# Start-up of the first token block split by tile over two DMA queues and two PSUM banks, with semaphore counts rebased, some ACT and DVE work reordered, and the final output slot accumulated in one half-bank

A Trainium2 kernel in raw Bass, reviewed for correctness before it was run.

## The reference

~~~python
import numpy as np
import jax
import jax.numpy as jnp
def _softmax(x, axis=-1):
    return jax.nn.softmax(x, axis=axis)
def _gelu(x):
    return jax.nn.gelu(x, approximate=True)
def _silu(x):
    return jax.nn.silu(x)
def _sigmoid(x):
    return jax.nn.sigmoid(x)
def _layernorm(x, axis=-1, eps=1e-05):
    m = jnp.mean(x, axis=axis, keepdims=True)
    v = jnp.var(x, axis=axis, keepdims=True)
    return (x - m) / jnp.sqrt(v + eps)
def _scatter_add(tgt, idx, src, axis=0):
    return tgt.at[idx].add(src)
def _segment_sum(src, seg, n):
    return jax.ops.segment_sum(src, seg, n)
kernel_name = 'mk_seq_preln_d1_jaxref_r4_61c83c'
def setup_inputs(seed: int=0):
    np.random.seed(seed)
    _w = jnp.asarray
    def _L0_attn_setup():
        import jax, jax.numpy as jnp
        import numpy as np
        D_MODEL = 256
        N_HEADS = 16
        D_HEAD = D_MODEL // N_HEADS
        B, T = (2, 512)
        EPS = 1e-05
        key = jax.random.key(seed)
        ks = jax.random.split(key, 5)
        s = 1.0 / np.sqrt(D_MODEL)
        return {'x': jax.random.normal(ks[0], (B, T, D_MODEL), dtype=jnp.float32), 'W_q': jax.random.normal(ks[1], (D_MODEL, D_MODEL), dtype=jnp.float32) * s, 'W_k': jax.random.normal(ks[2], (D_MODEL, D_MODEL), dtype=jnp.float32) * s, 'W_v': jax.random.normal(ks[3], (D_MODEL, D_MODEL), dtype=jnp.float32) * s, 'W_o': jax.random.normal(ks[4], (D_MODEL, D_MODEL), dtype=jnp.float32) * s, 'gn_weight': jnp.ones((D_MODEL,), dtype=jnp.float32), 'gn_bias': jnp.zeros((D_MODEL,), dtype=jnp.float32)}
    _L0_attn_in = _L0_attn_setup()
    def _L0_ffn_setup():
        import jax, jax.numpy as jnp
        import numpy as np
        E = 8
        TOPK = 2
        PRIME = 11
        HASH_OFF = 7919
        N_SHARED = 1
        key = jax.random.key(seed)
        ks = jax.random.split(key, 8)
        B, T, C, Hs, Hr = (4, 2048, 256, 512, 256)
        sc = lambda k, shape, fan: jax.random.normal(k, shape, jnp.float32) * fan ** (-0.5)
        return {'x': jax.random.normal(ks[0], (B, T, C), jnp.float32), 't_emb': jax.random.normal(ks[1], (B, C), jnp.float32), 'sw1': sc(ks[2], (C, Hs), C), 'sb1': jnp.zeros((Hs,), jnp.float32), 'sw3': sc(ks[3], (C, Hs), C), 'sb3': jnp.zeros((Hs,), jnp.float32), 'sw2': sc(ks[4], (Hs, C), Hs), 'sb2': jnp.zeros((C,), jnp.float32), 'w1': sc(ks[5], (E, C, Hr), C), 'b1': jnp.zeros((E, Hr), jnp.float32), 'w2': sc(ks[6], (E, Hr, C), Hr), 'b2': jnp.zeros((E, C), jnp.float32)}
    _L0_ffn_in = _L0_ffn_setup()
    _d = {'L0_attn_x': _L0_attn_in['x'], 'L0_attn_W_q': _L0_attn_in['W_q'], 'L0_attn_W_k': _L0_attn_in['W_k'], 'L0_attn_W_v': _L0_attn_in['W_v'], 'L0_attn_W_o': _L0_attn_in['W_o'], 'L0_attn_gn_weight': _L0_attn_in['gn_weight'], 'L0_attn_gn_bias': _L0_attn_in['gn_bias'], 'L0_ffn_t_emb': _L0_ffn_in['t_emb'], 'L0_ffn_sw1': _L0_ffn_in['sw1'], 'L0_ffn_sb1': _L0_ffn_in['sb1'], 'L0_ffn_sw3': _L0_ffn_in['sw3'], 'L0_ffn_sb3': _L0_ffn_in['sb3'], 'L0_ffn_sw2': _L0_ffn_in['sw2'], 'L0_ffn_sb2': _L0_ffn_in['sb2'], 'L0_ffn_w1': _L0_ffn_in['w1'], 'L0_ffn_b1': _L0_ffn_in['b1'], 'L0_ffn_w2': _L0_ffn_in['w2'], 'L0_ffn_b2': _L0_ffn_in['b2']}
    _x0 = _d['L0_attn_x']
    _d['L0_attn_x'] = jax.random.normal(jax.random.fold_in(jax.random.key(seed), 1), (4, 1024, 256), dtype=_x0.dtype)
    del _x0
    return _d
def reference(L0_attn_x, L0_attn_W_q, L0_attn_W_k, L0_attn_W_v, L0_attn_W_o, L0_attn_gn_weight, L0_attn_gn_bias, L0_ffn_t_emb, L0_ffn_sw1, L0_ffn_sb1, L0_ffn_sw3, L0_ffn_sb3, L0_ffn_sw2, L0_ffn_sb2, L0_ffn_w1, L0_ffn_b1, L0_ffn_w2, L0_ffn_b2):
    def _L0_attn_ref(x, W_q, W_k, W_v, W_o, gn_weight, gn_bias):
        import jax, jax.numpy as jnp
        import numpy as np
        D_MODEL = 256
        N_HEADS = 16
        D_HEAD = D_MODEL // N_HEADS
        B, T = (2, 512)
        EPS = 1e-05
        b, t, dm = x.shape
        h, dh = (N_HEADS, D_HEAD)
        gammas = 1.0 - 2.0 ** (-5.0 - jnp.arange(h, dtype=jnp.float32))
        q = (x @ W_q.T).reshape(b, t, h, dh)
        k = (x @ W_k.T).reshape(b, t, h, dh)
        v = (x @ W_v.T).reshape(b, t, h, dh)
        idx = jnp.arange(t)
        diff = idx[:, None] - idx[None, :]
        pow_ = jnp.maximum(diff, 0).astype(jnp.float32)
        decay = jnp.where(diff >= 0, gammas[:, None, None] ** pow_, 0.0)
        scale = jnp.sqrt(jnp.float32(dh))
        attn = jnp.einsum('bihd,bjhd->bhij', q, k) * decay[None] / scale
        y = jnp.einsum('bhij,bjhd->bihd', attn, v)
        mean = y.mean(axis=(1, 3), keepdims=True)
        var = y.var(axis=(1, 3), keepdims=True)
        yn = (y - mean) / jnp.sqrt(var + EPS)
        yn = yn.reshape(b, t, dm) * gn_weight + gn_bias
        return yn @ W_o.T
    def _L0_ffn_ref(x, t_emb, sw1, sb1, sw3, sb3, sw2, sb2, w1, b1, w2, b2):
        import jax, jax.numpy as jnp
        import numpy as np
        E = 8
        TOPK = 2
        PRIME = 11
        HASH_OFF = 7919
        N_SHARED = 1
        B, T, C = x.shape
        N = B * T
        xf = x.reshape(N, C)
        shared = jax.nn.silu(xf @ sw1 + sb1) * (xf @ sw3 + sb3) @ sw2 + sb2
        tok = jnp.arange(N)
        out = jnp.zeros((N, C), x.dtype)
        for k in range(TOPK):
            exp_ids = (tok * PRIME + k * HASH_OFF) % E
            sort_idx = jnp.argsort(exp_ids)
            xs = xf[sort_idx].reshape(E, N // E, C)
            h = jax.nn.gelu(jnp.einsum('enc,ech->enh', xs, w1) + b1[:, None, :], approximate=False)
            y = jnp.einsum('enh,ehc->enc', h, w2) + b2[:, None, :]
            out = out.at[sort_idx].add(y.reshape(N, C))
        out = out / TOPK
        return ((shared + out) / (N_SHARED + 1)).reshape(B, T, C)
    x = L0_attn_x
    x = x + _L0_attn_ref(_layernorm(x, axis=-1), L0_attn_W_q, L0_attn_W_k, L0_attn_W_v, L0_attn_W_o, L0_attn_gn_weight, L0_attn_gn_bias)
    x = x + _L0_ffn_ref(_layernorm(x, axis=-1), L0_ffn_t_emb, L0_ffn_sw1, L0_ffn_sb1, L0_ffn_sw3, L0_ffn_sb3, L0_ffn_sw2, L0_ffn_sb2, L0_ffn_w1, L0_ffn_b1, L0_ffn_w2, L0_ffn_b2)
    return x
_drawn_inputs = setup_inputs
def setup_inputs(seed=0):
    import zlib
    import numpy as np
    out = dict(_drawn_inputs(seed))
    spreads = {'L0_attn_gn_weight': (1.0, 0.2),
     'L0_attn_gn_bias': (0.0, 0.1),
     'L0_ffn_sb1': (0.0, 0.375),
     'L0_ffn_sb3': (0.0, 0.393),
     'L0_ffn_sb2': (0.0, 0.1),
     'L0_ffn_b1': (0.0, 0.503),
     'L0_ffn_b2': (0.0, 0.341)}
    factors = {}
    for name, (base, spread) in spreads.items():
        noise = np.random.default_rng([zlib.crc32(name.encode()), seed]).standard_normal(out[name].shape)
        drawn = base * np.exp(spread * noise) if base else spread * noise
        out[name] = jnp.asarray(drawn.astype(out[name].dtype))
    for name, factor in factors.items():
        out[name] = (out[name] * factor).astype(out[name].dtype)
    return out
~~~

## The kernel before

This version passed the check below.

Parts that the change does not touch are left out, as marked.

~~~python
import itertools
from contextlib import ExitStack
import concourse.bass as bass
from concourse import mybir
F32 = mybir.dt.float32
F32R = mybir.dt.float32r
ALU = mybir.AluOpType
ACT = mybir.ActivationFunctionType
P = 128
NBATCH, T, D = 4, 1024, 256
CB = D // P
NH, DH = 16, 16
EPS = 1e-5
SUPER = 256
NSUP = T // SUPER
PARTS = NBATCH * NSUP
TILES = SUPER // P
CH = 64
CPS = SUPER // CH
CPB = T // CH
GROUPS = NH * DH // P
PAIRS = 4
NE = 8
HS, HR = 512, 256
MS, MR = HS // P, HR // P
HALF = T // 2
WARM_UP = (5, 2)
ORDER = [NE - 1] + list(range(NE - 1))
HIGH_STEPS = (0, 1, 2, 3, 4, 6, 7, 8, 10, 11, 12)
LOAD_STEPS = (0, 1, 2, 3, 4, 5, 6, 7, 9)
LN2_GATES, BIAS_GATES = (1, 2, 3, 4), (5, 6)
LOW_STEPS = (2, 3, 4, 6, 7, 8, 10, 11, 12, 14, 15)
MASK_COLS = dict(ident=(0, P), blockmask=(P, 2 * P), headmean=(2 * P, 3 * P), causal=(3 * P, 3 * P + CH),
                  parity=(3 * P + CH, 3 * P + CH + 2), fade=(3 * P + CH + 2, 3 * P + CH + 4))
MASK_W = 3 * P + CH + 4
class SplitWeight:
    def __init__(self, nc, ctx, name, shape, lo_first=False):
        if not lo_first:
            self.hi = ctx.enter_context(nc.sbuf_tensor(name + "_hi", shape, F32R))
        with nc.sbuf_tensor(name + "_raw", shape, F32) as self.raw:
            pass
        self.lo = ctx.enter_context(nc.sbuf_tensor(name + "_lo", shape, F32R))
        if lo_first:
            self.hi = ctx.enter_context(nc.sbuf_tensor(name + "_hi", shape, F32R))
# ... lines 45 to 47 left out
class JoinedWeight:
    def __init__(self, nc, ctx, name, shape):
        p, n, *rest = shape
        with ExitStack() as at:
            at.enter_context(nc.sbuf_tensor(name + "_before", shape, F32))
            self.raw = at.enter_context(nc.sbuf_tensor(name + "_raw", shape, F32))
        self.both = ctx.enter_context(nc.sbuf_tensor(name + "_both", [p, 2 * n, *rest], F32R))
        self.hi, self.lo = self.both[:, 0:n], self.both[:, n:2 * n]
def moe_retention(nc, xa, xs, wattn, gnw, gnb, sw1, sw3, sw2, w1, w2, sb1, sb3, b1, sb2, b2, decay, masks, out):
    bias_dram = nc.dram_tensor("bias_scratch", [NE, D], F32).ap()
    x1_dram = nc.dram_tensor("x1_scratch", [NBATCH, P, NE * D], F32).ap()
    last = NBATCH - 1
    with ExitStack() as ctx:
        def sem(name):
            return ctx.enter_context(nc.semaphore(name))
        banks = [ctx.enter_context(nc.psum_tensor(f"bank{i}", [P, 512], F32)) for i in range(8)]
        p_bank, y_bank = banks[0:4], banks[4]
        a_bank, b_bank, c_bank = banks[5:8]
        last_out_bank = (c_bank, p_bank[2], y_bank, p_bank[3])
        h1_bank, h3_bank = (a_bank, p_bank[0]), (b_bank, p_bank[1])
        t2_bank = (b_bank, a_bank, p_bank[0], p_bank[1])
        e_bank, o_bank = (p_bank[2], p_bank[3], a_bank, b_bank), (y_bank, c_bank)
        def sb(name, shape, dt=F32, stack=ctx):
            return stack.enter_context(nc.sbuf_tensor(name, shape, dt))
        sw1_split = SplitWeight(nc, ctx, "sw1", [P, CB, HS])
        sw3_split = SplitWeight(nc, ctx, "sw3", [P, CB, HS])
        sw2_split = JoinedWeight(nc, ctx, "sw2", [P, MS, D])
        msk = sb("msk", [P, MASK_W])
# ... lines 76 to 98 left out
        with ExitStack() as phase1:
# ... lines 100 to 114 left out
            for i in range(2):
                yhi[i] = sb_1(f"yhi{i}", [P, GROUPS, NE, P], F32R)
                if i:
                    with nc.sbuf_tensor("slot_scratch", [P, 3, D], F32) as slot_scratch:
# ... lines 119 to 139 left out
        def const(name):
            return msk[:, slice(*MASK_COLS[name])]
        def slots_of_y():
            return y_bank[:].rearrange("p (g n s) -> p g s n", g=GROUPS, s=NE)
        def expert_buffer(e):
            return 3 if e == NE - 1 else e % 3
        ident, headmean, causal, parity, fade = (const(n) for n in ("ident", "headmean", "causal", "parity", "fade"))
        x_landed = [sem(f"x_landed{i}") for i in range(NSUP)]
        w_landed = [sem(f"w{n}_landed") for n in "qkvo"]
        dec_landed, msk_landed, gn_landed = sem("dec_landed"), sem("msk_landed"), sem("gn_landed")
        xres_landed = [sem(f"xres{j}_landed") for j in range(4)]
        x1_stored = [sem(f"x1{j}_stored") for j in range(4)]
        whi_ready, wlo_ready, v_cleared, kexp_cleared, half_set = (
            sem(n) for n in ("whi_ready", "wlo_ready", "v_cleared", "kexp_cleared", "half_set"))
        dve_passed, pool_passed = sem("dve_passed"), sem("pool_passed")
        ln_stats, ln_aggr, ln_var, ln_rstd, xn_ready = (sem(n) for n in ("ln_stats", "ln_aggr", "ln_var", "ln_rstd", "xn_ready"))
        t_done, xhi_ready, xlo_ready = sem("t_done"), sem("xhi_ready"), sem("xlo_ready")
        q_done, k_done, v_done, kt_done = (sem(n) for n in ("q_done", "k_done", "v_done", "kt_done"))
        qT_ready, kT_ready, keo_ready, v_copied, kexp_copied = (
# ... lines 159 to 183 left out
                return (sw1_split, sw3_split)[i], slice(0, CB)
            if i == 6:
                return sw2_split, slice(0, MS)
            w, n = (w1_split, i - 2) if i < 6 else (w2_split, i - 7)
            return w, slice(2 * n, 2 * n + 2)
        @block.sync
        def _(sp):
            def load_x(h):
                if h >= NSUP:
                    sp.wait_ge(t_done, h - NSUP + 1)
                sp.dma_start(xin[h % NSUP][:], xa[h]).then_inc(x_landed[h % NSUP], 16)
            def load_ffn(i, half):
                w, at = ffn_piece(i)
                n = (at.stop - at.start) // 2
                at = slice(at.start + n * half, at.start + n * (half + 1))
                src = (sw1, sw3, w1, w1, w1, w1, sw2, w2, w2, w2, w2)[i]
                sp.dma_start(w.raw[:, at], src[:, at]).then_inc(ffn_landed[i], 16)
            def slots_of(x, j):
                return x.rearrange("p (s d) -> p s d", s=NE)[:, 2 * j:2 * j + 2, :]
# ... lines 203 to 210 left out
                at = slice(2 * j, 2 * j + 2)
                sp.dma_start(slot_bias[:, at, :], bias_dram[at].partition_broadcast(P)).then_inc(slots_landed, 16)
            def store(b, first, end):
                sp.wait_ge(o_ready, b * NE + end)
                at = slice(first, end)
                sp.dma_start(out[b].rearrange("p (s d) -> p s d", s=NE)[:, at, :], xr[:, at, :]).then_inc(stored, 16)
            def load_xl(b, half):
                at = slice(4 * half, 4 * half + 4)
                sp.dma_start(xl[:, at, :], x1_dram[b].rearrange("p (s d) -> p s d", s=NE)[:, at, :]).then_inc(xl_landed[half], 16)
            load_x(0)
            sp.dma_start(msk[:], masks).then_inc(msk_landed, 16)
            load_x(1)
            sp.dma_start(dec[:], decay).then_inc(dec_landed, 16)
            load_x(2)
            load_x(3)
            sp.dma_start(gn_w[:], gnw).then_inc(gn_landed, 16)
            sp.dma_start(gn_b[:], gnb).then_inc(gn_landed, 16)
            load_x(4)
            load_ffn(0, 0)
            load_ffn(0, 1)
            load_x(5)
            load_ffn(1, 0)
# ... lines 233 to 236 left out
            sp.dma_start(bias_in[:, 2, :], sb2.partition_broadcast(NE)).then_inc(bias_landed, 16)
            sp.dma_start(wo_raw[:], wattn[:, 3]).then_inc(w_landed[3], 16)
            for dst, src in ((s1b, sb1), (s3b, sb3), (r1b, b1)):
                sp.dma_start(dst[:], src).then_inc(c2_landed, 16)
            def step(h):
# ... lines 242 to 262 left out
                if h == 3:
                    sp.wait_ge(bias_part, 4)
                    sp.dma_start(bias_dram, bias_in[:, 0, :]).then_inc(bias_stored, 16)
                if h == 10:
                    sp.wait_ge(bias_stored, 16)
                if h in (10, 14):
                    load_slot_bias((h - 10) // 2)
                    load_slot_bias((h - 10) // 2 + 1)
                if h + 3 <= PARTS:
                    sp.wait_ge(t_done, h + 3)
                if h + 6 < PARTS:
                    load_x(h + 6)
                if h == 11:
                    load_xl(0, 0)
                if h == 13:
                    load_xl(0, 1)
            for h in range(PARTS):
                step(h)
            sp.dma_start(xr[:], x1_dram[0]).then_inc(xr_landed, 16)
            for j in (2, 3):
                store_x1(last - 1, j)
# ... lines 284 to 292 left out
            for b in range(last):
# ... lines 294 to 299 left out
                sp.wait_ge(stored, (b + 1) * 32)
                sp.dma_start(xr[:], x1_dram[b + 1]).then_inc(xr_landed, 16)
            store(last, 0, 4)
            store(last, 4, 7)
# ... lines 304 to 306 left out
        def _(pe):
            def split_product(o, w, x, first=True, last=True):
                n = len(w)
                for c in range(n):
# ... lines 311 to 313 left out
                return mm
            def wide_product(o, x, w):
                n = len(w)
                for c in range(n):
                    hi, lo = x[c]
                    nc.tensor.matmul(o.rearrange("p (k d) -> p k d", k=2), hi, w[c], start=c == 0, stop=c == n - 1, skip_group_check=True)
                    mm = nc.tensor.matmul(o[:, 0:D], lo, w[c][:, 0, :], start=False, stop=c == n - 1, skip_group_check=True)
                return mm
            def transpose_x(h):
                pe.wait_ge(xn_ready, h + 1)
                if h:
                    pe.wait_ge(qT_ready, h)
                for c in range(CB):
                    for t in range(TILES):
                        mm = nc.tensor.transpose(b_bank[:, c * SUPER + t * P:c * SUPER + (t + 1) * P],
                                                 xin[h % NSUP][:, t, c * P:(c + 1) * P], ident)
                mm.then_inc(t_done, 1)
            def project_v(h):
                if h == 0:
                    pe.wait_ge(wlo_ready, 3)
                else:
                    pe.wait_ge(s_ready, h)
                for t in range(TILES):
                    w = [(xhi[:, c, t * P:(t + 1) * P], xlo[:, c, t * P:(t + 1) * P]) for c in range(CB)]
                    mm = split_product(a_bank[:, t * D:(t + 1) * D], w, [(wqkv_split.hi[:, 2, c, :], wqkv_split.lo[:, 2, c, :]) for c in range(CB)])
                mm.then_inc(v_done, 1)
            def project_channels(bank, i, done):
                x = [(xhi[:, c, :], xlo[:, c, :]) for c in range(CB)]
                for g in range(GROUPS):
                    w = [(wqkv_split.hi[:, i, c, g * P:(g + 1) * P], wqkv_split.lo[:, i, c, g * P:(g + 1) * P]) for c in range(CB)]
                    mm = split_product(bank[:, g * SUPER:(g + 1) * SUPER], w, x)
                mm.then_inc(done, 1)
            def project_k(h):
                pe.wait_ge(xlo_ready, h + 1)
                if h == 0:
                    pe.wait_ge(wlo_ready, 1)
                else:
                    pe.wait_ge(kexp_copied, h)
                project_channels(c_bank, 1, k_done)
            def project_q(h):
                if h == 0:
                    pe.wait_ge(wlo_ready, 2)
                project_channels(b_bank, 0, q_done)
            def k_by_tokens(h):
                pe.wait_ge(kT_ready, h + 1)
                for t in range(TILES):
                    for g in range(GROUPS):
                        o = (t * GROUPS + g) * P
                        mm = nc.tensor.transpose(c_bank[:, o:o + P], kT[:, g, t * P:(t + 1) * P], ident)
                mm.then_inc(kt_done, 1)
            def scores(h):
                pe.wait_ge(keo_ready, h + 1)
                pe.wait_ge(qT_ready, h + 1)
                b, s = h // NSUP, h % NSUP
                if b and s == 1:
# ... lines 369 to 493 left out
            def shared(b, i):
# ... lines 495 to 500 left out
                for w13, bank, done, read in ((sw1_split, h1_bank, h1_done, sil_ready), (sw3_split, h3_bank, h3_done, gf_ready)):
                    if i >= 2:
                        pe.wait_ge(read, b * 8 + (i - 1))
                    w = [(w13.hi[:, c, m * P:(m + 1) * P], w13.lo[:, c, m * P:(m + 1) * P]) for c in range(CB)]
                    split_product(bank[m % 2][:], w, x).then_inc(done, 1)
            def expert(b, q):
                e = ORDER[q]
# ... lines 508 to 513 left out
                for m in range(MR):
                    w = [(w1_split.hi[:, e, c, m * P:(m + 1) * P], w1_split.lo[:, e, c, m * P:(m + 1) * P]) for c in range(CB)]
                    mm = split_product(e_bank[q % 4][:, m * 2 * P:(m + 1) * 2 * P], w, x)
                mm.then_inc(e_done, 1)
            def slot(b, s):
                if s in (0, 4):
                    pe.wait_ge(glo_ready, b * 8 + (s + 4))
                if s >= 2:
                    pe.wait_ge(o_ready, b * NE + (s - 1))
                half, at = s // 4, slice(s % 4 * P, (s % 4 + 1) * P)
                g = [(ghi[half][:, m, at], glo[half][:, m, at]) for m in range(MS)]
                w = [sw2_split.both[:, m::MS, :] for m in range(MS)]
                if s == 0:
                    pe.wait_ge(elo_ready, b * NE + 2)
                elif s < NE - 1:
                    pe.wait_ge(elo_ready, b * NE + (s + 2))
                for e, part in (((s - 1) % NE, 1), (s, 0)):
                    k = expert_buffer(e)
                    g += [(ehi[k][:, m, part * P:(part + 1) * P], elo[k][:, m, part * P:(part + 1) * P]) for m in range(MR)]
                    w += [w2_split.both[:, e::NE, m, :] for m in range(MR)]
                wide_product(o_bank[s % 2][:], g, w).then_inc(slot_done, 1)
            def experts(b):
                for q in range(3):
                    expert(b, q)
                for q in range(3, NE):
                    expert(b, q)
                    slot(b, q - 3)
                for i in range(NE - 3, NE):
                    slot(b, i)
            pe.wait_ge(v_cleared, 1)
            zeros = vexp[0][:].rearrange("p c h e -> p (c h e)")
            def warm_up(n):
                for _ in range(n):
                    nc.tensor.matmul(c_bank[:, 0:2 * P], zeros[:, 0:P], zeros[:, 0:2 * P], start=True, stop=True)
            warm_up(WARM_UP[0])
            pe.wait_ge(msk_landed, 16)
            transpose_x(0)
            warm_up(WARM_UP[1])
            project_k(0)
            project_q(0)
            project_v(0)
            k_by_tokens(0)
            transpose_x(1)
            scores(0)
            for h in range(PARTS):
                step(h)
# ... lines 560 to 576 left out
            pe.wait_ge(ffn_lo, 11)
            with pe.Fori(0, last) as b:
                experts(b)
                for i in range(2 * MS):
                    shared(b + 1, i)
            experts(last)
        @block.scalar
        def _(act):
            def high_x(h):
                act.wait_ge(t_done, h + 1)
                nc.scalar.activation(xhi[:].rearrange("p c t -> p (c t)"), b_bank[:], ACT.Copy).then_inc(xhi_ready, 1)
            def by_heads(dst, bank):
                src = bank[:].rearrange("p (t r h e) -> p t r h e", t=TILES, h=2, e=DH)
                dst = dst[:].rearrange("p (t f) r (h e) -> p t f r h e", f=2, h=2)
                for f in range(2):
                    for h2 in range(2):
                        cp = nc.scalar.activation(dst[64 * h2:64 * h2 + 64, :, f, :, h2, :],
                                                  src[64 * f:64 * f + 64, :, :, h2, :], ACT.Copy)
                return cp
            def copy_v(h):
                act.wait_ge(v_done, h + 1)
                by_heads(vexp[h % 2], a_bank).then_inc(v_copied, 1)
            def copy_k(h):
                act.wait_ge(kt_done, h + 1)
                by_heads(kexp, c_bank).then_inc(kexp_copied, 1)
            def spread_k(h):
                act.wait_ge(kT_ready, h + 1)
                for odd in range(2):
                    cp = nc.scalar.activation(keo[:, :, :, odd, :], kT[:].rearrange("p g (c j) -> p c g j", c=CPS), ACT.Copy,
                                              scale=parity[:, odd:odd + 1])
                cp.then_inc(keo_ready, 1)
            def high_y(h):
                b, s = h // NSUP, h % NSUP
                act.wait_ge(y_done, h + 1)
                if b > 1:
                    act.wait_ge(o_done, (b - 1) * 4)
                n = SUPER // NE
                nc.scalar.activation(yhi[b % 2][:, :, :, s * n:(s + 1) * n], slots_of_y(), ACT.Copy).then_inc(yhi_ready, 1)
            def high_wo(b):
                act.wait_ge(gn_a, b + 1)
                if b == 0:
                    act.wait_ge(w_landed[3], 16)
                if b:
                    act.wait_ge(o_done, b * 4)
                for c in range(CB):
                    hi = nc.scalar.activation(wo_hi[:, c, :], wo_raw[:, c, :], ACT.Copy, scale=y_a[:, c:c + 1])
                hi.then_inc(wohi_ready, 1)
            def copy_bias(b, bank):
                act.wait_ge(ob_done, b + 1)
                nc.scalar.activation(o_bias[:], bank[:, 0:D], ACT.Copy).then_inc(ob_copied, 1)
            def high_ffn(i):
                w, at = ffn_piece(i)
                act.wait_ge(ffn_landed[i], 32)
                if i >= 6:
                    nc.scalar.activation(w.raw[:, at], w.raw[:, at], ACT.Copy, scale=0.5 if i == 6 else 0.25).then_inc(ffn_scaled, 1)
                    act.wait_ge(ffn_scaled, i - 5)
                nc.scalar.activation(w.hi[:, at], w.raw[:, at], ACT.Copy).then_inc(ffn_hi, 1)
            def step(h):
                b, s = h // NSUP, h % NSUP
                if b and s == 1:
                    high_wo(b - 1)
                if h + 1 < PARTS:
                    spread_k(h + 1)
                else:
                    for j in range(4):
                        high_x2(0, j)
                if b and s == 1:
                    copy_bias(b - 1, p_bank[1])
                high_y(h)
                if h + 1 < PARTS:
                    copy_k(h + 1)
                    copy_v(h + 1)
                if h + 2 < PARTS:
                    high_x(h + 2)
                if h in HIGH_STEPS:
                    high_ffn(HIGH_STEPS.index(h))
            def high_x2(b, j):
                half, c = j // CB, j % CB
                if isinstance(b, int) and b == 0:
                    act.wait_ge(t2_done, j + 1)
                    src = t2_bank[j][:]
                else:
                    act.wait_ge(x2t_ready, (b - 1) * 2 + (half + 1))
                    src = x2t[:, c, half * HALF:(half + 1) * HALF]
                cp = nc.scalar.activation(x2hi[:, c, half * HALF:(half + 1) * HALF], src, ACT.Copy)
# ... lines 662 to 664 left out
            def silu(b, i):
                m = i % MS
                act.wait_ge(h1_done, b * 8 + (i + 1))
                if i >= 2:
                    act.wait_ge(gf_ready, b * 8 + (i - 1))
                nc.scalar.activation(sil[i % 2][:], h1_bank[i % 2][:], ACT.Silu, bias=s1b[:, m:m + 1]).then_inc(sil_ready, 1)
            def high_gate(b, i):
                act.wait_ge(gf_ready, b * 8 + (i + 1))
                nc.scalar.activation(ghi[i // MS][:, i % MS, :], gf[i % 3][:], ACT.Copy).then_inc(ghi_ready, 1)
            def experts(b, more):
                for q in range(NE):
                    e = ORDER[q]
                    act.wait_ge(e_done, b * NE + (q + 1))
                    if q >= 2:
                        act.wait_ge(elo_ready, b * NE + (q - 1))
                    for m in range(MR):
                        ge = nc.scalar.activation(hf[q % 2][:, m, :], e_bank[q % 4][:, m * 2 * P:(m + 1) * 2 * P], ACT.Gelu,
                                                  bias=r1b[:, e, m:m + 1])
                    ge.then_inc(gelu_ready, 1)
                    act.wait_ge(gelu_ready, b * NE + (q + 1))
                    if q >= 4:
                        act.wait_ge(slot_done, b * NE + (q - 2))
                    nc.scalar.activation(ehi[expert_buffer(e)][:], hf[q % 2][:], ACT.Copy).then_inc(ehi_ready, 1)
                    if q == 1:
                        high_gate(b, 2 * MS - 1)
                if more:
                    for j in range(4):
                        high_x2(b + 1, j)
            for i in (1, 0, 2):
                act.dma_start(wqkv_split.raw[:, i], wattn[:, i]).then_inc(w_landed[i], 16)
            for i in (1, 0, 2):
                act.wait_ge(w_landed[i], 16)
                nc.scalar.activation(wqkv_split.hi[:, i], wqkv_split.raw[:, i], ACT.Copy).then_inc(whi_ready, 1)
                if i == 0:
                    high_x(0)
            act.wait_ge(msk_landed, 16)
            spread_k(0)
            high_x(1)
            act.wait_ge(kexp_cleared, 1)
            copy_k(0)
            act.wait_ge(v_cleared, 2)
            copy_v(0)
            for h in range(PARTS):
                step(h)
            for i in range(2):
                silu(0, i)
            high_gate(0, 0)
            high_gate(0, 1)
            high_wo(last)
            silu(0, 2)
# ... lines 715 to 720 left out
            for j in range(4):
                act.wait_ge(x1_stored[j], NBATCH * 16)
            with act.Fori(0, last) as b:
                experts(b, True)
# ... lines 725 to 730 left out
        def _(dve):
            def passed(s, value):
                dve.wait_ge(s, value)
                dve.sem_inc(dve_passed, 1)
            def ln_sums(h):
                x = xin[h % NSUP]
                dve.wait_ge(x_landed[h % NSUP], (h // NSUP + 1) * 16)
                for t in range(TILES):
                    st = nc.vector.bn_stats(ln_st[:, t, :], x[:, t, :])
                st.then_inc(ln_stats, 1)
                passed(ln_stats, h + 1)
                for t in range(TILES):
                    ag = nc.vector.bn_aggr(ln_mv[:, t, :], ln_st[:, t, :])
                ag.then_inc(ln_aggr, 1)
                dve.wait_ge(ln_aggr, h + 1)
                nc.vector.tensor_scalar(ln_ve[:], ln_mv[:, :, 1], EPS, None, ALU.add).then_inc(ln_var, 1)
            def ln_apply(h):
                x = xin[h % NSUP]
                dve.wait_ge(ln_rstd, h + 1)
                for t in range(TILES):
                    ts = nc.vector.tensor_scalar(x[:, t, :], x[:, t, :], ln_mv[:, t, 0:1], ln_r[:, t:t + 1], ALU.subtract, ALU.mult)
                ts.then_inc(xn_ready, 1)
            def low_x(h):
                dve.wait_ge(xhi_ready, h + 1)
                nc.vector.tensor_tensor(xlo[:].rearrange("p c t -> p (c t)"), b_bank[:],
                                        xhi[:].rearrange("p c t -> p (c t)").bitcast(F32), ALU.subtract).then_inc(xlo_ready, 1)
            def decay_k(h):
                dve.wait_ge(k_done, h + 1)
                nc.vector.tensor_tensor(kT[:], c_bank[:].rearrange("p (g t) -> p g t", g=GROUPS), dec[:, 1],
                                        ALU.mult).then_inc(kT_ready, 1)
            def decay_q(h):
                dve.wait_ge(q_done, h + 1)
                nc.vector.tensor_tensor(qT[h % 2][:], b_bank[:].rearrange("p (g t) -> p g t", g=GROUPS), dec[:, 0],
                                        ALU.mult).then_inc(qT_ready, 1)
            def mask_scores(h, pairs):
                dve.wait_ge(sc_done, h + 1)
# ... lines 767 to 769 left out
            def add_state(h):
# ... lines 771 to 776 left out
                else:
                    dve.wait_ge(s_carried, b * (NSUP - 1) + s)
                    nc.vector.tensor_tensor(now[:, :, 1:3, :], sums[:, :, 0:2, :],
                                            now[:, :, 0, :].unsqueeze(2).broadcast_to([P, GROUPS, 2, 32]), ALU.add).then_inc(s_first, 1)
                dve.wait_ge(s_first, h + 1)
                nc.vector.tensor_tensor(now[:, :, 3:5, :], sums[:, :, 2:4, :],
# ... lines 783 to 840 left out
            def step(h):
# ... lines 842 to 870 left out
                    gn_channels(b)
                    for j in (2, 3):
                        residual(b - 1, j, p_bank[j])
                    low_y(h)
                    return
                low_y(h)
                y_sums(h)
                if h + 3 < PARTS:
                    ln_apply(h + 3)
                else:
                    ln2_apply(0, h + 3 - PARTS)
                if b and s >= 2:
                    for j in range(2 * (s - 2), 2 * (s - 2) + 2):
                        residual(b - 1, j, p_bank[j])
                if h + 2 < PARTS:
                    low_x(h + 2)
                if s == NSUP - 1:
                    gn_channels(b)
                if b and s == 0:
                    gn_affine(b - 1)
            def ln2_sums(b, half):
                dve.wait_ge(xl_landed[half], (b + 1) * 16)
                for t in range(4):
                    bs = nc.vector.bn_stats(ln2_st[:, t, :], xl[:, 4 * half + t, :])
# ... lines 895 to 899 left out
                dve.wait_ge(ln2_aggr, b * 2 + (half + 1))
                nc.vector.tensor_scalar(ln2_ve[:], ln2_mv[:, :, 1], EPS, None, ALU.add).then_inc(ln2_var, 1)
            def ln2_apply(b, half):
                dve.wait_ge(ln2_rstd, b * 2 + (half + 1))
                for t in range(4):
                    ts = nc.vector.tensor_scalar(xl[:, 4 * half + t, :], xl[:, 4 * half + t, :], ln2_mv[:, t, 0:1], ln2_r[:, t:t + 1],
                                                 ALU.subtract, ALU.mult)
                ts.then_inc(xn2_ready, 1)
            def turn_x2(b, first, end):
                for n in range(first, end):
# ... lines 910 to 926 left out
            def gate(b, i):
# ... lines 928 to 932 left out
                nc.vector.scalar_tensor_tensor(gf[i % 3][:], h3_bank[i % 2][:], s3b[:, m:m + 1], sil[i % 2][:],
                                               ALU.add, ALU.mult).then_inc(gf_ready, 1)
            def low_gate(b, i):
                half, m = i // MS, i % MS
                dve.wait_ge(ghi_ready, b * 8 + (i + 1))
                nc.vector.tensor_tensor(glo[half][:, m, :], gf[i % 3][:], ghi[half][:, m, :].bitcast(F32),
                                        ALU.subtract).then_inc(glo_ready, 1)
            def low_expert(b, q):
                k = expert_buffer(ORDER[q])
                dve.wait_ge(ehi_ready, b * NE + (q + 1))
                nc.vector.tensor_tensor(elo[k][:], hf[q % 2][:], ehi[k][:].bitcast(F32), ALU.subtract).then_inc(elo_ready, 1)
            def add_slot(b, s):
                if s == 0:
                    dve.wait_ge(biased, (b + 1) * 2)
                dve.wait_ge(slot_done, b * NE + (s + 1))
                nc.vector.tensor_tensor(xr[:, s, :], o_bank[s % 2][:, 0:D], xr[:, s, :], ALU.add).then_inc(o_half, 1)
                dve.wait_ge(o_half, b * NE + (s + 1))
                nc.vector.tensor_tensor(xr[:, s, :], o_bank[s % 2][:, D:2 * D], xr[:, s, :], ALU.add).then_inc(o_ready, 1)
            def experts(b, more):
                runs = itertools.pairwise(itertools.accumulate((0, 2, 1, 2, 5, 5, 5, 5, 4, 3)))
                def turn():
                    if more:
                        turn_x2(b + 1, *next(runs))
                turn()
                low_expert(b, 0)
# ... lines 958 to 982 left out
            def beside_gates(b, i):
# ... lines 984 to 986 left out
                if i in BIAS_GATES:
                    n = BIAS_GATES.index(i)
                    if n == 0:
                        dve.wait_ge(xr_landed, (b + 1) * 16)
                        dve.wait_ge(slots_landed, 64)
                    at = slice(4 * n, 4 * n + 4)
                    nc.vector.tensor_tensor(xr[:, at, :], xr[:, at, :], slot_bias[:, at, :], ALU.add).then_inc(biased, 1)
            for i in range(2):
                nc.vector.memset(vexp[i][:], 0.0).then_inc(v_cleared, 1)
            ln_sums(0)
            ln_apply(0)
            def low_w(i):
                lo, raw, hi = (w[:, (1, 0, 2)[i]] for w in (wqkv_split.lo, wqkv_split.raw, wqkv_split.hi))
                dve.wait_ge(whi_ready, i + 1)
                nc.vector.tensor_tensor(lo, raw, hi.bitcast(F32), ALU.subtract).then_inc(wlo_ready, 1)
            low_w(0)
            low_w(1)
            low_x(0)
            low_w(2)
            ln_sums(1)
            ln_apply(1)
            dve.wait_ge(msk_landed, 16)
            dve.wait_ge(dec_landed, 16)
            decay_k(0)
            decay_q(0)
            ln_sums(2)
            low_x(1)
            ln_apply(2)
            dve.wait_ge(gn_landed, 32)
            for h in range(PARTS):
                step(h)
            gate(0, 0)
            gn_spread(last, c_bank)
            low_gate(0, 0)
# ... lines 1021 to 1049 left out
        def _(pool):
# ... lines 1051 to 1059 left out
            def spread_bias(b):
                pool.wait_ge(gn_ready, b + 1)
                if b:
                    pool.wait_ge(ob_done, b)
                nc.gpsimd.tensor_copy(y_bb[:], y_b[:].unsqueeze(2).broadcast_to([P, GROUPS, P])).then_inc(bb_ready, 1)
            def bias_xres(b):
                pool.wait_ge(ob_copied, b + 1)
                for j in range(4):
                    pool.wait_ge(xres_landed[j], (b + 1) * 16)
                    part = xres[:, 2 * j:2 * j + 2, :]
                    nc.gpsimd.tensor_tensor(part, part, o_bias[:].unsqueeze(1).broadcast_to([P, 2, D]), ALU.add).then_inc(xres_biased, 1)
            def low_ffn(i):
                w, at = ffn_piece(i)
                passed(ffn_hi, i + 1)
                nc.gpsimd.tensor_tensor(w.lo[:, at], w.raw[:, at], w.hi[:, at].bitcast(F32), ALU.subtract).then_inc(ffn_lo, 1)
            def step(h):
                b, s = h // NSUP, h % NSUP
                if b and s == 0:
                    gn_power(b - 1)
                if b and s == 1:
                    spread_bias(b - 1)
                if h + 3 < PARTS:
                    ln_power(h + 3)
                if h + 3 >= PARTS and h + 1 < PARTS:
                    ln2_power(0, h + 3 - PARTS)
                if b and s == 0:
                    pool.wait_ge(gn_ready, b)
                elif h + 3 < PARTS:
                    pool.wait_ge(xn_ready, h + 4)
                elif h + 1 < PARTS:
                    pool.wait_ge(xn2_ready, h + 4 - PARTS)
                if h == 1:
                    slot_biases()
                if b and s == 1:
                    bias_xres(b - 1)
                if h in LOW_STEPS:
                    low_ffn(LOW_STEPS.index(h))
            def ln2_power(b, half):
                pool.wait_ge(ln2_var, b * 2 + (half + 1))
                nc.gpsimd.tensor_tensor(ln2_r[:], ln2_ve[:], minus_half[:], ALU.pow).then_inc(ln2_rstd, 1)
            def slot_biases():
                pool.wait_ge(bias_landed, 64)
                at = bias_in[:, 0, :]
                nc.gpsimd.tensor_tensor(at, at, bias_in[:, 1, :], ALU.add).then_inc(bias_part, 1)
                pool.wait_ge(bias_part, 1)
                nc.gpsimd.tensor_scalar(at, at, 0.5, None, ALU.mult).then_inc(bias_part, 1)
                pool.wait_ge(bias_part, 2)
                nc.gpsimd.tensor_tensor(at, at, bias_in[:, 2, :], ALU.add).then_inc(bias_part, 1)
                pool.wait_ge(bias_part, 3)
                nc.gpsimd.tensor_scalar(at, at, 0.5, None, ALU.mult).then_inc(bias_part, 1)
            nc.gpsimd.memset(minus_half[:], -0.5).then_inc(half_set, 1)
            pool.wait_ge(half_set, 1)
            nc.gpsimd.memset(kexp[:], 0.0).then_inc(kexp_cleared, 1)
            for h in range(3):
# ... lines 1114 to 1122 left out
def constants():
# ... lines 1124 to 1135 left out
    masks[:, slice(*MASK_COLS["causal"])] = np.tile(time[None, :] >= time[:, None], (2, 1))
# ... lines 1137 to 1139 left out
def kernel(**inputs):
# ... lines 1141 to 1171 left out
    args = {k: nc.dram_tensor(k, v.shape, mybir.dt.from_np(v.dtype), kind="ExternalInput").ap() for k, v in arrays.items()}
    out = nc.dram_tensor("out", [NBATCH, P, NE * D], F32, kind="ExternalOutput").ap()
# ... lines 1174 to 1178 left out
~~~

## The change

The change shortens the head and tail of the kernel. The first token block is loaded, normalised, transposed and split tile by tile, using `b_bank` and `y_bank` so that the PE, ACT and DVE overlap; the constants arrive in smaller DMAs, each with its own semaphore. Because block 0 now raises `xn_ready`, `t_done`, `xhi_ready` and `xlo_ready` twice, every later wait on them moves up by one. At the end, the last slot folds all three split products into one 256-column accumulation, so DVE needs a single add before the final store.

~~~diff
--- before.py
+++ after.py
@@ -23,9 +23,9 @@
 NE = 8
 HS, HR = 512, 256
 MS, MR = HS // P, HR // P
 HALF = T // 2
-WARM_UP = (5, 2)
+WARM_UP = (5, 1)
 ORDER = [NE - 1] + list(range(NE - 1))
 HIGH_STEPS = (0, 1, 2, 3, 4, 6, 7, 8, 10, 11, 12)
 LOAD_STEPS = (0, 1, 2, 3, 4, 5, 6, 7, 9)
 LN2_GATES, BIAS_GATES = (1, 2, 3, 4), (5, 6)
@@ -62,8 +62,9 @@
             return ctx.enter_context(nc.semaphore(name))
         banks = [ctx.enter_context(nc.psum_tensor(f"bank{i}", [P, 512], F32)) for i in range(8)]
         p_bank, y_bank = banks[0:4], banks[4]
         a_bank, b_bank, c_bank = banks[5:8]
+        x0_bank = (b_bank, y_bank)
         last_out_bank = (c_bank, p_bank[2], y_bank, p_bank[3])
         h1_bank, h3_bank = (a_bank, p_bank[0]), (b_bank, p_bank[1])
         t2_bank = (b_bank, a_bank, p_bank[0], p_bank[1])
         e_bank, o_bank = (p_bank[2], p_bank[3], a_bank, b_bank), (y_bank, c_bank)
@@ -145,9 +146,11 @@
             return 3 if e == NE - 1 else e % 3
         ident, headmean, causal, parity, fade = (const(n) for n in ("ident", "headmean", "causal", "parity", "fade"))
         x_landed = [sem(f"x_landed{i}") for i in range(NSUP)]
         w_landed = [sem(f"w{n}_landed") for n in "qkvo"]
-        dec_landed, msk_landed, gn_landed = sem("dec_landed"), sem("msk_landed"), sem("gn_landed")
+        x0_landed, ident_landed = sem("x0_landed"), sem("ident_landed")
+        deck_landed, decq_landed = sem("deck_landed"), sem("decq_landed")
+        msk_landed, gn_landed = sem("msk_landed"), sem("gn_landed")
         xres_landed = [sem(f"xres{j}_landed") for j in range(4)]
         x1_stored = [sem(f"x1{j}_stored") for j in range(4)]
         whi_ready, wlo_ready, v_cleared, kexp_cleared, half_set = (
             sem(n) for n in ("whi_ready", "wlo_ready", "v_cleared", "kexp_cleared", "half_set"))
@@ -189,9 +192,9 @@
         @block.sync
         def _(sp):
             def load_x(h):
                 if h >= NSUP:
-                    sp.wait_ge(t_done, h - NSUP + 1)
+                    sp.wait_ge(t_done, h - NSUP + 2)
                 sp.dma_start(xin[h % NSUP][:], xa[h]).then_inc(x_landed[h % NSUP], 16)
             def load_ffn(i, half):
                 w, at = ffn_piece(i)
                 n = (at.stop - at.start) // 2
@@ -216,12 +219,15 @@
                 sp.dma_start(out[b].rearrange("p (s d) -> p s d", s=NE)[:, at, :], xr[:, at, :]).then_inc(stored, 16)
             def load_xl(b, half):
                 at = slice(4 * half, 4 * half + 4)
                 sp.dma_start(xl[:, at, :], x1_dram[b].rearrange("p (s d) -> p s d", s=NE)[:, at, :]).then_inc(xl_landed[half], 16)
-            load_x(0)
-            sp.dma_start(msk[:], masks).then_inc(msk_landed, 16)
+            sp.dma_start(xin[0][:, 0, :], xa[0, :, 0, :]).then_inc(x_landed[0], 16)
+            sp.dma_start(ident, masks[:, slice(*MASK_COLS["ident"])]).then_inc(ident_landed, 16)
+            sp.dma_start(wqkv_split.raw[:, 0], wattn[:, 0]).then_inc(w_landed[0], 16)
             load_x(1)
-            sp.dma_start(dec[:], decay).then_inc(dec_landed, 16)
+            sp.dma_start(dec[:, 1], decay[:, 1]).then_inc(deck_landed, 16)
+            sp.dma_start(msk[:, P:MASK_W], masks[:, P:MASK_W]).then_inc(msk_landed, 16)
+            sp.dma_start(dec[:, 0], decay[:, 0]).then_inc(decq_landed, 16)
             load_x(2)
             load_x(3)
             sp.dma_start(gn_w[:], gnw).then_inc(gn_landed, 16)
             sp.dma_start(gn_b[:], gnb).then_inc(gn_landed, 16)
@@ -268,9 +274,9 @@
                 if h in (10, 14):
                     load_slot_bias((h - 10) // 2)
                     load_slot_bias((h - 10) // 2 + 1)
                 if h + 3 <= PARTS:
-                    sp.wait_ge(t_done, h + 3)
+                    sp.wait_ge(t_done, h + 4)
                 if h + 6 < PARTS:
                     load_x(h + 6)
                 if h == 11:
                     load_xl(0, 0)
@@ -319,11 +325,10 @@
                     nc.tensor.matmul(o.rearrange("p (k d) -> p k d", k=2), hi, w[c], start=c == 0, stop=c == n - 1, skip_group_check=True)
                     mm = nc.tensor.matmul(o[:, 0:D], lo, w[c][:, 0, :], start=False, stop=c == n - 1, skip_group_check=True)
                 return mm
             def transpose_x(h):
-                pe.wait_ge(xn_ready, h + 1)
-                if h:
-                    pe.wait_ge(qT_ready, h)
+                pe.wait_ge(xn_ready, h + 2)
+                pe.wait_ge(qT_ready, h)
                 for c in range(CB):
                     for t in range(TILES):
                         mm = nc.tensor.transpose(b_bank[:, c * SUPER + t * P:c * SUPER + (t + 1) * P],
                                                  xin[h % NSUP][:, t, c * P:(c + 1) * P], ident)
@@ -343,9 +348,9 @@
                     w = [(wqkv_split.hi[:, i, c, g * P:(g + 1) * P], wqkv_split.lo[:, i, c, g * P:(g + 1) * P]) for c in range(CB)]
                     mm = split_product(bank[:, g * SUPER:(g + 1) * SUPER], w, x)
                 mm.then_inc(done, 1)
             def project_k(h):
-                pe.wait_ge(xlo_ready, h + 1)
+                pe.wait_ge(xlo_ready, h + 2)
                 if h == 0:
                     pe.wait_ge(wlo_ready, 1)
                 else:
                     pe.wait_ge(kexp_copied, h)
@@ -530,9 +535,12 @@
                 for e, part in (((s - 1) % NE, 1), (s, 0)):
                     k = expert_buffer(e)
                     g += [(ehi[k][:, m, part * P:(part + 1) * P], elo[k][:, m, part * P:(part + 1) * P]) for m in range(MR)]
                     w += [w2_split.both[:, e::NE, m, :] for m in range(MR)]
-                wide_product(o_bank[s % 2][:], g, w).then_inc(slot_done, 1)
+                if isinstance(b, int) and s == NE - 1:
+                    split_product(o_bank[s % 2][:, 0:D], g, [(x[:, 0, :], x[:, 1, :]) for x in w]).then_inc(slot_done, 1)
+                else:
+                    wide_product(o_bank[s % 2][:], g, w).then_inc(slot_done, 1)
             def experts(b):
                 for q in range(3):
                     expert(b, q)
                 for q in range(3, NE):
@@ -545,10 +553,14 @@
             def warm_up(n):
                 for _ in range(n):
                     nc.tensor.matmul(c_bank[:, 0:2 * P], zeros[:, 0:P], zeros[:, 0:2 * P], start=True, stop=True)
             warm_up(WARM_UP[0])
-            pe.wait_ge(msk_landed, 16)
-            transpose_x(0)
+            pe.wait_ge(ident_landed, 16)
+            for t in range(TILES):
+                pe.wait_ge(xn_ready, t + 1)
+                for c in range(CB):
+                    mm = nc.tensor.transpose(x0_bank[t][:, c * P:(c + 1) * P], xin[0][:, t, c * P:(c + 1) * P], ident)
+                mm.then_inc(t_done, 1)
             warm_up(WARM_UP[1])
             project_k(0)
             project_q(0)
             project_v(0)
@@ -582,9 +594,9 @@
             experts(last)
         @block.scalar
         def _(act):
             def high_x(h):
-                act.wait_ge(t_done, h + 1)
+                act.wait_ge(t_done, h + 2)
                 nc.scalar.activation(xhi[:].rearrange("p c t -> p (c t)"), b_bank[:], ACT.Copy).then_inc(xhi_ready, 1)
             def by_heads(dst, bank):
                 src = bank[:].rearrange("p (t r h e) -> p t r h e", t=TILES, h=2, e=DH)
                 dst = dst[:].rearrange("p (t f) r (h e) -> p t f r h e", f=2, h=2)
@@ -639,11 +651,11 @@
                     spread_k(h + 1)
                 else:
                     for j in range(4):
                         high_x2(0, j)
+                high_y(h)
                 if b and s == 1:
                     copy_bias(b - 1, p_bank[1])
-                high_y(h)
                 if h + 1 < PARTS:
                     copy_k(h + 1)
                     copy_v(h + 1)
                 if h + 2 < PARTS:
@@ -689,20 +701,24 @@
                         high_gate(b, 2 * MS - 1)
                 if more:
                     for j in range(4):
                         high_x2(b + 1, j)
-            for i in (1, 0, 2):
+            act.dma_start(xin[0][:, 1, :], xa[0, :, 1, :]).then_inc(x0_landed, 16)
+            for i in (1, 2):
                 act.dma_start(wqkv_split.raw[:, i], wattn[:, i]).then_inc(w_landed[i], 16)
             for i in (1, 0, 2):
                 act.wait_ge(w_landed[i], 16)
                 nc.scalar.activation(wqkv_split.hi[:, i], wqkv_split.raw[:, i], ACT.Copy).then_inc(whi_ready, 1)
-                if i == 0:
-                    high_x(0)
+                if i == 1:
+                    for t in range(TILES):
+                        act.wait_ge(t_done, t + 1)
+                        nc.scalar.activation(xhi[:, :, t * P:(t + 1) * P], x0_bank[t][:, 0:CB * P].rearrange("p (c t) -> p c t", c=CB),
+                                             ACT.Copy).then_inc(xhi_ready, 1)
             act.wait_ge(msk_landed, 16)
             spread_k(0)
-            high_x(1)
             act.wait_ge(kexp_cleared, 1)
             copy_k(0)
+            high_x(1)
             act.wait_ge(v_cleared, 2)
             copy_v(0)
             for h in range(PARTS):
                 step(h)
@@ -736,8 +752,10 @@
                 x = xin[h % NSUP]
                 dve.wait_ge(x_landed[h % NSUP], (h // NSUP + 1) * 16)
                 for t in range(TILES):
                     st = nc.vector.bn_stats(ln_st[:, t, :], x[:, t, :])
+                ln_rest(h, st)
+            def ln_rest(h, st):
                 st.then_inc(ln_stats, 1)
                 passed(ln_stats, h + 1)
                 for t in range(TILES):
                     ag = nc.vector.bn_aggr(ln_mv[:, t, :], ln_st[:, t, :])
@@ -748,11 +766,12 @@
                 x = xin[h % NSUP]
                 dve.wait_ge(ln_rstd, h + 1)
                 for t in range(TILES):
                     ts = nc.vector.tensor_scalar(x[:, t, :], x[:, t, :], ln_mv[:, t, 0:1], ln_r[:, t:t + 1], ALU.subtract, ALU.mult)
-                ts.then_inc(xn_ready, 1)
+                    if h == 0 or t == TILES - 1:
+                        ts.then_inc(xn_ready, 1)
             def low_x(h):
-                dve.wait_ge(xhi_ready, h + 1)
+                dve.wait_ge(xhi_ready, h + 2)
                 nc.vector.tensor_tensor(xlo[:].rearrange("p c t -> p (c t)"), b_bank[:],
                                         xhi[:].rearrange("p c t -> p (c t)").bitcast(F32), ALU.subtract).then_inc(xlo_ready, 1)
             def decay_k(h):
                 dve.wait_ge(k_done, h + 1)
@@ -876,13 +895,13 @@
                 low_y(h)
                 y_sums(h)
                 if h + 3 < PARTS:
                     ln_apply(h + 3)
-                else:
-                    ln2_apply(0, h + 3 - PARTS)
                 if b and s >= 2:
                     for j in range(2 * (s - 2), 2 * (s - 2) + 2):
                         residual(b - 1, j, p_bank[j])
+                if h + 3 >= PARTS:
+                    ln2_apply(0, h + 3 - PARTS)
                 if h + 2 < PARTS:
                     low_x(h + 2)
                 if s == NSUP - 1:
                     gn_channels(b)
@@ -944,8 +963,11 @@
             def add_slot(b, s):
                 if s == 0:
                     dve.wait_ge(biased, (b + 1) * 2)
                 dve.wait_ge(slot_done, b * NE + (s + 1))
+                if isinstance(b, int) and b == last and s == NE - 1:
+                    nc.vector.tensor_tensor(xr[:, s, :], o_bank[s % 2][:, 0:D], xr[:, s, :], ALU.add).then_inc(o_ready, 1)
+                    return
                 nc.vector.tensor_tensor(xr[:, s, :], o_bank[s % 2][:, 0:D], xr[:, s, :], ALU.add).then_inc(o_half, 1)
                 dve.wait_ge(o_half, b * NE + (s + 1))
                 nc.vector.tensor_tensor(xr[:, s, :], o_bank[s % 2][:, D:2 * D], xr[:, s, :], ALU.add).then_inc(o_ready, 1)
             def experts(b, more):
@@ -992,24 +1014,32 @@
                     at = slice(4 * n, 4 * n + 4)
                     nc.vector.tensor_tensor(xr[:, at, :], xr[:, at, :], slot_bias[:, at, :], ALU.add).then_inc(biased, 1)
             for i in range(2):
                 nc.vector.memset(vexp[i][:], 0.0).then_inc(v_cleared, 1)
-            ln_sums(0)
+            for t in range(TILES):
+                dve.wait_ge((x_landed[0], x0_landed)[t], 16)
+                st = nc.vector.bn_stats(ln_st[:, t, :], xin[0][:, t, :])
+            ln_rest(0, st)
             ln_apply(0)
             def low_w(i):
                 lo, raw, hi = (w[:, (1, 0, 2)[i]] for w in (wqkv_split.lo, wqkv_split.raw, wqkv_split.hi))
                 dve.wait_ge(whi_ready, i + 1)
                 nc.vector.tensor_tensor(lo, raw, hi.bitcast(F32), ALU.subtract).then_inc(wlo_ready, 1)
             low_w(0)
+            for t in range(TILES):
+                dve.wait_ge(xhi_ready, t + 1)
+                at = slice(t * P, (t + 1) * P)
+                nc.vector.tensor_tensor(xlo[:, :, at], x0_bank[t][:, 0:CB * P].rearrange("p (c t) -> p c t", c=CB),
+                                        xhi[:, :, at].bitcast(F32), ALU.subtract).then_inc(xlo_ready, 1)
             low_w(1)
-            low_x(0)
+            ln_sums(1)
             low_w(2)
-            ln_sums(1)
+            dve.wait_ge(deck_landed, 16)
+            decay_k(0)
             ln_apply(1)
+            dve.wait_ge(decq_landed, 16)
+            decay_q(0)
             dve.wait_ge(msk_landed, 16)
-            dve.wait_ge(dec_landed, 16)
-            decay_k(0)
-            decay_q(0)
             ln_sums(2)
             low_x(1)
             ln_apply(2)
             dve.wait_ge(gn_landed, 32)
@@ -1084,9 +1114,9 @@
                     ln2_power(0, h + 3 - PARTS)
                 if b and s == 0:
                     pool.wait_ge(gn_ready, b)
                 elif h + 3 < PARTS:
-                    pool.wait_ge(xn_ready, h + 4)
+                    pool.wait_ge(xn_ready, h + 5)
                 elif h + 1 < PARTS:
                     pool.wait_ge(xn2_ready, h + 4 - PARTS)
                 if h == 1:
                     slot_biases()
~~~

## The check

The check is the build for the chip, then a run in the instruction-level simulator with its race detector on. The run must end, and the outputs must be finite and agree with the reference within bounds. The ways it can end:

A. it passes
B. a data race: two accesses to the same memory (SBUF, PSUM or DRAM) that nothing orders, a PSUM bank conflict among them
C. a semaphore race: a wait that different increments can meet, or an increment or clear that is not ordered with a wait and can change what the wait sees
D. deadlock or hang: instructions wait on each other for ever, whether the build finds the cycle, the simulator stops, or the run times out
E. NaN or inf turns up in an output or on the way
F. wrong values: finite, but they differ from the reference by more than the check allows
G. a read of memory that was never written or still holds another tile's data, or an access out of bounds
H. the build refuses the kernel: no space, an operand or instruction that the hardware rules do not allow, or a check of the builder such as low-precision accumulation
I. the chip stops the program with an error

## The review, before the run

**Rebased counts.** Block 0 raises `xn_ready`, `t_done`, `xhi_ready` and `xlo_ready` to 2, and each later block adds one, so block h ends at h+2.
- `transpose_x`, `high_x`, `low_x` and `project_k` all wait for h+2.
- `load_x(h)` reuses the slot of block h-4 and waits for `h - NSUP + 2`, which is that block's transpose.
- The SP step waits for `h + 4`. Its largest value, at h=13, is 17, and the PE gives 2+15=17.
- Pool waits for `xn_ready` h+5 after `ln_apply(h + 3)`. Its largest value, at h=11, is 16, which is reached.

**First-block PSUM.** PE writes tile 0 into `b_bank[:, 0:256]` and tile 1 into `y_bank[:, 0:256]`. ACT reads each after `t_done` t+1, and DVE after `xhi_ready` t+1. The PE writes `c_bank` with `warm_up` meanwhile. The next write to `b_bank` (`project_q(0)`) and the first y product both follow `pe.wait_ge(xlo_ready, h + 2)` in `project_k(0)`. That wait covers both readers, so no bank has two engines at once. The unwritten upper half of `b_bank` is not read before `project_q(0)` fills the bank.

**Layout.** Column block c of `x0_bank[t]` is the transpose of channels c·128 to c·128+127. It goes to `xhi[:, c, t*P:(t+1)*P]`, the same place as before.

**Loads.** `xin[0]` halves land on `x_landed[0]` and `x0_landed`, and `bn_stats` waits for each. `x_landed[0]` is 16 after the first load and 32 after `load_x(4)`, as `ln_sums(4)` expects. That reload waits for `t_done` 2, so both transposes have read the slot. `w_landed[0]` still has one producer, now SP.

**Constants.** PE now waits only for `ident_landed`. Its later reads of other mask columns follow `scores(0)`, which waits for `keo_ready`. ACT raises that after `act.wait_ge(msk_landed, 16)`, so the order is transitive. DVE waits for the mask before any step, and for `deck_landed` and `decq_landed` before their use.

**Start-up cycle hunt.** DVE runs `ln_apply(0)`, `low_w(0)`, low x, `low_w(1)`, `ln_sums(1)`, `low_w(2)`, `decay_k(0)`, `ln_apply(1)`, `decay_q(0)`. PE's `transpose_x(1)` needs `xn_ready` 3 and `qT_ready` 1, and both come before `low_x(1)`. ACT's `high_x(1)` now follows `copy_k(0)`. That needs `kt_done`, which PE raises before `transpose_x(1)`. `high_x(1)` overwrites `xhi` after `t_done` 3, hence after `project_v(0)`. There is no cycle.

**Norm scratch.** `ln_sums(1)` overwrites `ln_mv` after DVE has waited for `xhi_ready` 2, which lies behind both `ln_apply(0)` instructions. Pool writes `ln_r` only after the matching `ln_var`.

**DVE step order.** `ln2_apply(0, 1)` moves behind `residual` at h=14. The residual needs the output projection and Pool's `bias_xres(2)` from step 13. Pool's gate there is `xn2_ready` 1, met in DVE step 13, where s=1 has no residual. The half-1 x2 transposes use `p_bank[0]` and `p_bank[1]`, so they should follow the projections held there.

**ACT step order.** This deserves the least trust, because the PE step body is left out. `high_y(h)` now precedes `copy_bias`. A hang would need PE to wait for `ob_copied` before the y product of the same step. The y product uses `y_bank`, while the bias sits in `p_bank[1]`, next needed by `scores(h + 1)`. ACT consumes y before `copy_k(h + 1)`, which suggests that PE issues y before those scores.

**Last slot.** In PE `b` is an int only for `experts(last)`, and DVE tests the same slot. `x[:, 0, :]` and `x[:, 1, :]` are the high and low weights. The three products now share columns 0:256, opened by one start, so a single add is complete. The PSUM page's rule that a start clears the whole bank's bits harms nothing, since the bank has one group. `o_half` has no later waiter, and `o_ready` still reaches 32.

**Build rules.** DVE keeps one PSUM input per instruction, the slices are ordinary, and three semaphores net are added.

Chances: A 86%, B 4%, C 1%, D 4%, E 1%, F 2%, G 1%, H 1%, I 0%.
Forecast: A

## The result

The version passed the check. It also gave the right result on a Trainium2 chip.

## Which parts matter

Each of these was run through the same check:

- the change without its part at lines 347 to 586 (from `pe.wait_ge(xlo_ready, h + 1)`) of the kernel before: read memory that it had not written, or went out of bounds ("RuntimeError: Attempt to read data for sbuf tensor xhi (id: 57) accessed memory that's partially uninitialized")

## Why

**Block 0's double count.** `ln_apply(0)`, the new PE start-up loop, the ACT loop and the DVE loop each raise their semaphore once per tile. After block 0, `xn_ready`, `t_done`, `xhi_ready` and `xlo_ready` all stand at 2, and block h ends at h+2. Every later wait shown moves with it, up to `sp.wait_ge(t_done, h + 4)`. At h=13 that asks for 17, and the PE supplies 2+15=17.

**The first K projection.** `project_channels` reads `xhi[:, c, :]`, all 256 tokens, but ACT and DVE now fill them in two halves of 128. `pe.wait_ge(xlo_ready, h + 2)` asks for 2 at h=0. The second `xlo_ready` follows the second `xhi_ready`, so both halves of both tensors are written.

One run decides here. Without lines 347 to 586, the PE start-up is a single `transpose_x(0)` that raises `t_done` once, and `project_k(0)` waits only for `xlo_ready` 1. ACT's second half needs `t_done` 2, which then comes from `transpose_x(1)`, later than `project_k(0)` in PE order. PE thus reads `xhi` with 128 token columns never written. That matches "accessed memory that's partially uninitialized". The message names the tensor and not the instruction, so the step is counted from the code. That run removed several pieces together, so a slip in the `project_k` wait alone was not run.

**The two start-up banks.** PE writes `b_bank` for tile 0 and `y_bank` for tile 1. ACT reads each after `act.wait_ge(t_done, t + 1)`, and DVE after `dve.wait_ge(xhi_ready, t + 1)`. PE reuses both banks only behind `project_k(0)`'s wait, which comes after the last DVE read.

**Reloading `xin[0]`.** `load_x(4)` waits for `h - NSUP + 2`, which is 2, so both transposes have read the slot. The old `+ 1` would let the DMA overwrite it while tile 1's transpose may still be reading. This was not run.

**Constants in pieces.** Of the mask columns, the transposes shown read `ident` alone, covered by `ident_landed`. PE's later mask reads lie behind `scores(0)`, which waits for `keo_ready`, raised after ACT's `act.wait_ge(msk_landed, 16)`. `decay_k(0)` and `decay_q(0)` each have their own wait.

**Start-up order.** PE's `transpose_x(1)` needs `xn_ready` 3 and `qT_ready` 1. DVE issues `ln_apply(1)` and `decay_q(0)` before `low_x(1)`, and ACT's `copy_k(0)` before `high_x(1)` needs `kt_done`, with a wait on `kexp_cleared` ahead of it that Pool's early memset meets. In the start-up code shown, no engine waits for something placed behind its own wait.

**The last slot.** PE and DVE both choose the 256-column form for the final slot. The three products hi·hi, hi·lo and lo·hi now add in columns 0:256, so one DVE add is complete. Columns 256:512 are not read, and `o_ready` still reaches 32. Had DVE kept its second add, it would have read columns this slot never wrote. This was not run.

**Not settled.** The bodies of the PE step and of `split_product` are partly left out, so `copy_bias` after `high_y` and the start flags are supported by the pass alone. No run isolates the ACT and DVE step reorderings, the split DMAs or the last slot.

## On a chip

The version gave the right result on a Trainium2 chip, so nothing contradicts the simulator here. The Trainium skill's PSUM page says that two engines colliding on one bank and quadrant are not arbitrated, so the hand-over of `b_bank` and `y_bank` depends on the semaphores quoted above; nothing shown says how many chip runs were made.

## The review in hindsight

The forecast was right. The deciding step was the recount of the four semaphores from h+1 to h+2, with the largest waits on `t_done` and `xn_ready` checked against what is raised ("Its largest value, at h=13, is 17, and the PE gives 2+15=17"), together with the hunt for a start-up cycle.

One gap is real but harmless. The review listed `project_k` among the waits at h+2, but gave `pe.wait_ge(xlo_ready, h + 2)` no purpose beyond protecting the PSUM readers ("That wait covers both readers"). It did not say that the same wait keeps `project_k(0)` from reading an `xhi` that is only half written. That fault is the one the reduced version hit. The place it trusted least, `high_y` before `copy_bias`, depends on the PE step body left out above, and the single run with a part removed says nothing about it.

## What to carry to other kernels

When one stage is split into smaller pieces that each raise the same semaphore, list every wait on it and recount both its first value and its largest. A consumer that reads the whole buffer must wait for the last piece: with the PE start-up loop and the `project_k` wait reverted here, together with other pieces, the read hit memory only partly written. Treat the producer's new increments and the consumers' new thresholds as one unit, since keeping some of them without the others broke the kernel.
